# A change to a kernel

A Trainium2 kernel in raw Bass. Each change is traced through the code before it is run; then its result is given, and at the end why.

## The inputs

The reference program's inputs, by name, type and shape:

~~~text
x: float32 [6250, 128]
src: int32 [200000]
dst: int32 [200000]
L0_gnn_W1: float32 [128, 128]
L0_gnn_b1: float32 [128]
L0_gnn_W2: float32 [128, 128]
L0_gnn_b2: float32 [128]
L1_gnn_W_neigh: float32 [128, 128]
L1_gnn_b_neigh: float32 [128]
L1_gnn_W_edge: float32 [128, 256]
L1_gnn_b_edge: float32 [128]
L1_gnn_W_lin: float32 [128, 256]
L1_gnn_b_lin: float32 [128]
~~~

## The kernel

This version passes the check below. Parts that the changes do not touch are left out, as marked.

~~~python
from contextlib import ExitStack
import concourse.bass as bass
from concourse import mybir
P = 128
N_NODES, N_EDGES, D = 6250, 200000, 128
NB = -(-N_NODES // P)
LAST = N_NODES - (NB - 1) * P
G = 4
NG = -(-NB // G)
NBP = NG * G
GC = G * P
CH = 7
NCH = NB // CH
# ... lines 14 to 22 left out
def gnn(nc, x, src, dst, W1, b1, W2, b2, Wn, bn, We, be, Wl, bl, out):
    f32, bf16, i32, u8 = mybir.dt.float32, mybir.dt.bfloat16, mybir.dt.int32, mybir.dt.uint8
# ... lines 25 to 28 left out
    ds = bass.ds
    adj = nc.dram_tensor("adj", (NG, NCH, P, CH, GC), bf16, kind="Internal").ap()
    rows = nc.dram_tensor("slot_rows", (2, NB, NB, P), u8, kind="Internal").ap()
# ... lines 32 to 34 left out
    with ctx:
        def sb(name, shape, dt, c=ctx):
            return c.enter_context(nc.sbuf_tensor(name, shape, dt))
        def ps(name, shape, c):
            return c.enter_context(nc.psum_tensor(name, shape, f32))
        def sem(name):
            return ctx.enter_context(nc.semaphore(name))
        def wait(eng, s, value):
            if not isinstance(value, int) or value > 0:
                eng.wait_ge(s, value)
        xN = sb("xN", [P, NBP, D], f32)
        hT = sb("hT", [P, NBP * P], f32)
        dinvT = sb("dinvT", [P, NBP * P], f32)
        tab = sb("tab", [P, NB, 2, NB], bf16)
# ... lines 49 to 70 stand in the diff
            idS = sb("idS", [P, NT], bf16, c0)
            idD = sb("idD", [P, NT], bf16, c0)
            iotaS = sb("iotaS", [P, NB, WIN], bf16, c0)
            iotaR = sb("iotaR", [P, P, WIN], bf16, c0)
            dbase = sb("dbase", [P, NB], f32, c0)
            c1 = ExitStack()
            with c1:
# ... lines 78 to 89 left out
                s_pre, s_edge, s_w, s_x, s_b = (sem(n) for n in ("s_pre", "s_edge", "s_w", "s_x", "s_b"))
                s_const, s_dvec, s_col, s_colps, s_colout = (
                    sem(n) for n in ("s_const", "s_dvec", "s_col", "s_colps", "s_colout"))
                s_wt, s_wtout, s_win, s_w2, s_w2out = (
                    sem(n) for n in ("s_wt", "s_wtout", "s_win", "s_w2", "s_w2out"))
                s_pool = sem("s_pool")
                with nc.Block() as block:
# ... lines 97 to 113 left out
                    def _(act):
# ... lines 115 to 127 left out
                        for t, (w, scale) in enumerate(((W12, 1.0), (W22, 2.0), (ber, 1.0))):
                            nc.scalar.activation(w[:, :], pW[0][:, t * D:(t + 1) * D], ACT.Copy,
                                                 scale=scale).then_inc(s_w2out, 1)
# ... lines 131 to 157 left out
                    def _(dve):
                        nc.vector.memset(eD[:, FULL_G, :], PAD_DST).then_inc(s_pre, 1)
                        nc.vector.memset(eS[:, FULL_G, :], 0).then_inc(s_pre, 1)
                        nc.vector.memset(xN[:, NB - 1:NBP, :], 0.0).then_inc(s_pre, 1)
                        dve.wait_ge(s_const, 7)
                        nc.vector.tensor_copy(idCol[:, :], idColF[:, :]).then_inc(s_dvec, 1)
# ... lines 164 to 174 left out
                        nc.vector.scalar_tensor_tensor(out=keyR[:, :, :], in0=blkD[:, :, :], scalar=float(NB),
                                                       in1=blkS[:, :, :], op0=ALU.mult,
                                                       op1=ALU.add).then_inc(s_dvec, 1)
# ... lines 178 to 180 left out
                        nc.vector.tensor_scalar(blkS[:, :, :].bitcast(f32), eS[:, :, :], 1.0, None,
                                                ALU.add).then_inc(s_dvec, 1)
                        nc.vector.tensor_scalar(blkD[:, :, :].bitcast(f32), eD[:, :, :], 1.0, None,
                                                ALU.add).then_inc(s_dvec, 1)
# ... lines 185 to 189 left out
                        nc.vector.tensor_reduce(lessN[:, :], less[:, :, :], axis=AX.X,
                                                op=ALU.add).then_inc(s_dvec, 1)
# ... lines 192 to 196 left out
                                nc.vector.tensor_copy(t[:, g * P:g * P + k],
                                                      pT[n % 4][:, 0:k]).then_inc(s_colout, 1)
                                n += 1
# ... lines 200 to 206 stand in the diff
                    @block.tensor
                    def _(pe):
                        pe.wait_ge(s_const, 4)
                        pe.wait_ge(s_w, 5 * 16)
                        for t, k in enumerate((0, 3, 4)):
                            nc.tensor.transpose(pW[t][:, 0:D], wld[:, k, :], ident[:, :]).then_inc(s_wt, 1)
                        pe.wait_ge(s_wtout, 3)
                        pe.wait_ge(s_b, 8 * 16)
                        nc.tensor.matmul(pW[0][:, 0:D], wld[:, 1, :], Wl2T[:, :], start=True, stop=True)
                        nc.tensor.matmul(pW[0][:, D:2 * D], wld[:, 2, :], Wl2T[:, :], start=True, stop=True)
                        nc.tensor.matmul(pW[0][:, 2 * D:3 * D], bec[:, 0:1].to_broadcast([P, P]), Wl2T[:, :],
                                         start=True, stop=True).then_inc(s_w2, 1)
                        n = 0
                        for t, r in enumerate((keyR[:, :, :], blkS[:, :, :].bitcast(f32),
                                               blkD[:, :, :].bitcast(f32))):
                            pe.wait_ge(s_dvec, 10)
                            for g in range(0, EG, 4):
                                if n >= 4:
                                    pe.wait_ge(s_colout, n - 3)
                                for k in range(min(4, EG - g)):
                                    last = nc.tensor.transpose(pT[n % 4][:, k * P:(k + 1) * P], r[:, g + k, :],
                                                               ident[:, :])
                                last.then_inc(s_colps, 1)
# ... lines 230 to 391 left out
                        def leave(b, p):
                            act.wait_ge(q_bkt, b + 1)
                            nc.scalar.activation(cntB[:, ds(b, 1), :], pB[:, 0:NB].unsqueeze(1),
                                                 ACT.Copy).then_inc(q_bktout, 1)
                            act.wait_ge(q_slot, b + 1)
                            nc.scalar.activation(tab[:, ds(b, 1)].rearrange("p o v s -> p (o v s)"),
                                                 pS[p][:, 0:2 * NB], ACT.Copy).then_inc(q_tab, 1)
# ... lines 399 to 415 left out
                        def save(b, p):
                            sp.wait_ge(q_rowout, b + 1)
                            for v in range(2):
                                sp.dma_start(rows[v][:, ds(b, 1), :].rearrange("s o r -> s (o r)"),
                                             rowS[p][v * NB:(v + 1) * NB, :]).then_inc(q_rowdma[p], 16)
# ... lines 421 to 442 left out
                            def add(g, p):
                                dve.wait_ge(n_ht, g + 1)
                                nc.vector.tensor_tensor(
                                    xN[:, ds(g * G, G), :], xN[:, ds(g * G, G), :],
                                    pH[p][:, :].rearrange("p (k d) -> p k d", d=D), ALU.add).then_inc(n_add, 1)
# ... lines 448 to 506 left out
                        def turn(g, p):
                            pe.wait_ge(n_xn, g + 1)
                            wait(pe, n_out, g - 1 + (NG if add_hT else 0))
                            for k in range(G):
                                last = nc.tensor.transpose(pN[p][:, k * P:(k + 1) * P], xn[p][:, k, :],
                                                           ident[:, :])
                            last.then_inc(n_tr, 1)
# ... lines 514 to 535 left out
                        def leave(g, p):
                            act.wait_ge(n_tr, g + 1)
                            nc.scalar.activation(hT[:, ds(g * GC, GC)], pN[p][:, :], ACT.Relu).then_inc(n_out, 1)
# ... lines 539 to 550 left out
            pD = ps("pD", [P, GC], ca)
# ... lines 552 to 564 left out
                    def hot(g, c, p, nj):
                        n = g * NCH + c
                        wait(dve, a_mm, (n - 1) * CH)
                        for j in range(nj):
                            for v in range(2):
                                last = nc.vector.tensor_tensor(
                                    ohe[p][:, j, v], iotaN[:, :, :],
                                    tab[:, ds(g * G + j, 1), v, c * CH:(c + 1) * CH].to_broadcast([P, P, CH]),
                                    ALU.is_equal)
                        last.then_inc(a_oh, 1)
                        if c == 2 and not (isinstance(g, int) and g == 0):
                            degrees(g - 1)
# ... lines 577 to 652 left out
                    def leave(g, c, p, nj):
                        n = g * NCH + c
                        wait(act, a_dma[p], (n - p) * 8)
                        wait(act, a_deg, n - 1)
                        for i in range(CH):
                            act.wait_ge(a_mm, n * CH + i + 1)
                            nc.scalar.activation(blk[p][:, i, 0:nj * P], pA[i][:, 0:nj * P], ACT.Copy,
                                                 accum_out=cntP[:, ds(g, 1), c * CH + i]).then_inc(a_ev, 1)
# ... lines 661 to 674 left out
                    def save(g, c, p, nj):
                        n = g * NCH + c
                        sp.wait_ge(a_ev, (n + 1) * CH)
                        sp.dma_start(adj[ds(g, 1), c, :, :, 0:nj * P].rearrange("o p i n -> (o p) i n"),
                                     blk[p][:, :, 0:nj * P]).then_inc(a_dma[p], 16)
# ... lines 680 to 700 left out
                def each(eng, body):
                    body(0, 0)
                    body(1, 1)
                    with eng.Fori(1, NG // 2) as i:
                        body(i * 2, 0)
                        body(i * 2 + 1, 1)
                    body(NG - 1, 0)
# ... lines 708 to 756 left out
        def gcn_block(name, bias):
            cg = ExitStack()
            with cg:
                ring = sb(name + "_ring", [P, NCH, CH, GC], bf16, cg)
                sc = [sb(f"{name}_sc{i}", [P, GC], f32, cg) for i in range(2)]
                pO = [ps(f"{name}_p{i}", [P, GC], cg) for i in range(2)]
# ... lines 763 to 766 left out
                def each(eng, body):
                    body(0, 0, G)
                    body(1, 1, G)
                    with eng.Fori(1, NG // 2) as i:
                        body(i * 2, 0, G)
                        body(i * 2 + 1, 1, G)
                    body(NG - 1, 0, 1)
                with nc.Block() as block:
# ... lines 775 to 786 left out
                    def _(pe):
                        flag = pe.value_load(ctl[0:1, FLAG:FLAG + 1], min_val=0, max_val=1)
                        def own(g, p, nj, start):
                            for k in range(nj):
                                for part in range(3):
                                    last = nc.tensor.matmul(
                                        pO[p][:, k * P:(k + 1) * P],
                                        gp[:, ds(g * G + k, 1), part, :].rearrange("p o d -> p (o d)"),
                                        identb[:, :], start=start and part == 0, stop=part == 2,
                                        skip_group_check=True)
                            return last
                        def add(g, p, nj):
                            wait(pe, g_sc, g - 1)
                            for c in range(NCH):
                                pe.wait_ge(g_in[c], g * 16 + 16)
                                for i in range(CH):
                                    for part in range(3):
                                        last = nc.tensor.matmul(
# ... lines 805 to 817 left out
                    def _(dve):
                        flag = dve.value_load(ctl[0:1, FLAG:FLAG + 1], min_val=0, max_val=1)
                        def scale(g, p, nj):
                            dve.wait_ge(g_mm, g + 1)
                            wait(dve, g_out, g - 1)
                            nc.vector.tensor_tensor(sc[p][:, 0:nj * P], pO[p][:, 0:nj * P],
                                                    dinvT[:, ds(g * GC, nj * P)], ALU.mult).then_inc(g_sc, 1)
# ... lines 825 to 847 left out
                    def _(act):
                        flag = act.value_load(ctl[0:1, FLAG:FLAG + 1], min_val=0, max_val=1)
                        def leave(g, p, nj):
                            act.wait_ge(g_sc, g + 1)
                            nc.scalar.activation(hT[:, ds(g * GC, nj * P)], sc[p][:, 0:nj * P], ACT.Relu,
                                                 bias=bias[:, 0:1]).then_inc(g_out, 1)
                        with act.If(flag > 0):
                            each(act, leave)
        table_block("t1", W1s)
        gcn_block("g1", b1c)
# ... lines 858 to 878 stand in the diff
                    @block.scalar
                    def _(act):
                        def copy(g, p):
                            wait(act, h_mm, g - 1)
                            nc.scalar.activation(hs[p][:, :], hT[:, ds(g * GC, GC)], ACT.Copy).then_inc(h_hs, 1)
                        def bias(g, p):
                            act.wait_ge(h_mm, g + 1)
                            wait(act, h_y, g - 1)
# ... lines 887 to 896 stand in the diff
                        def two(g):
                            copy(g + 1, 0)
                            bias(g, 1)
# ... lines 900 to 902 left out
                        with act.Fori(1, (NG - 3) // 2) as i:
# ... lines 904 to 907 left out
                    @block.tensor
                    def _(pe):
# ... lines 910 to 930 stand in the diff
                        through(0, 0)
                        def two(g):
# ... lines 933 to 937 left out
                        with pe.Fori(1, (NG - 3) // 2) as i:
                            two(i * 2 + 1)
                        mul(NG - 1, 0)
                        through(NG - 2, 1)
# ... lines 942 to 980 stand in the diff
                            leave(i * 2, 0)
                            leave(i * 2 + 1, 1)
                        leave(NG - 1, 0)
            posT = dinvT
# ... lines 985 to 1017 stand in the diff
                            load(0)
                            with sp.Fori(1, NB) as a:
                                load(a)
# ... lines 1021 to 1088 stand in the diff
                            nc.vector.tensor_copy(hT[:, :], sumT[:, :])
# ... lines 1090 to 1171 stand in the diff
            pO = [ps(f"f_p{i}", [P, GC], ch) for i in range(2)]
            f_in, f_mm, f_cb, f_u2, f_u3, f_dma0, f_dma1 = (
                sem("f_" + n) for n in ("in", "mm", "cb", "u2", "u3", "dma0", "dma1"))
            f_dma = (f_dma0, f_dma1)
            def each(eng, body):
                body(0, 0)
                body(1, 1)
                with eng.Fori(1, NB // 2) as i:
                    body(i * 2, 0)
                    body(i * 2 + 1, 1)
                body(NB - 1, 0)
            with nc.Block() as block:
                @block.scalar
                def _(act):
                    def load(b, p):
                        wait(act, f_mm, b - 1)
                        for k, t in enumerate((posT, hT)):
                            last = nc.scalar.activation(hb[p][:, k, :], t[:, ds(b * P, P)], ACT.Copy)
                        last.then_inc(f_in, 1)
                    each(act, load)
                @block.tensor
                def _(pe):
                    def mul(b, p):
# ... lines 1195 to 1201 stand in the diff
                def _(dve):
                    def leave(b, p):
                        dve.wait_ge(f_mm, b + 1)
                        wait(dve, f_u3, b - 1)
                        nc.vector.scalar_tensor_tensor(out=u2[p][:, :], in0=ber[:, :], scalar=cntN[:, ds(b, 1)],
                                                       in1=pO[p][:, 0:D], op0=ALU.mult,
                                                       op1=ALU.add).then_inc(f_u2, 1)
                        dve.wait_ge(f_u2, b + 1)
                        wait(dve, f_dma[p], (b - p) * 8)
                        nc.vector.scalar_tensor_tensor(out=u3[p][:, :], in0=u2[p][:, :], scalar=rcnt[:, ds(b, 1)],
                                                       in1=xN[:, ds(b, 1), :].rearrange("p o d -> p (o d)"),
                                                       op0=ALU.mult, op1=ALU.add).then_inc(f_u3, 1)
                    each(dve, leave)
                @block.sync
                def _(sp):
                    def save(b, p, n=P):
                        sp.wait_ge(f_u3, b + 1)
                        sp.dma_start(out[ds(b * P, n), :], u3[p][0:n, :]).then_inc(f_dma[p], 16)
# ... lines 1220 to 1241 left out
~~~

## The check

Each version is built for the chip and then run in the instruction-level simulator with its race detector on. The run must end, and the outputs must be finite and agree with the reference within bounds. A version can fail by a data race, a semaphore race, a deadlock, NaN or inf, wrong values, a read of memory that it has not written, or a refusal by the build. The simulator fills memory that was never written with NaN and refuses most reads of bytes that still belong to an earlier tile. The race detector takes semaphore waits and drains, with what follows from them, as order. Queue order serves between TensorE's matmuls and transposes, except in the row-tile case below; on another engine it does not order a compute instruction's write after an earlier compute instruction's read, whatever the distance. It also counts as data races, when nothing orders them, two engines on one PSUM bank and 32-partition quadrant, reads included; two matmuls from different row tiles of one tiling mode into one bank and quadrant; and two Pool instructions in which different Q7 cores both read or both write the same 16 partitions, the cores being counted from each operand's start partition. A wait on an engine's compute instruction covers its earlier compute instructions. Most reads of SBUF or PSUM bytes last written under another tensor's name are refused, padding included.

## Change 1, to the kernel above

~~~diff
--- before.py
+++ after.py
@@ -49,22 +49,22 @@
         cntN = sb("cntN", [P, NB], f32)
         ident = sb("ident", [P, P], f32)
         identb = sb("identb", [P, P], bf16)
-        onesb = sb("onesb", [P, P], bf16)
         onesf = sb("onesf", [P, P], f32)
         iotaN = sb("iotaN", [P, P, CH], bf16)
-        tri = sb("tri", [P, P], bf16)
         idCol = sb("idCol", [P, 1], f32)
         idColF = sb("idColF", [P, 1], i32)
-        W1s, W2s = sb("W1s", [P, D], f32), sb("W2s", [P, D], f32)
-        WnT, Wl1T, Wl2T = (sb(n, [P, D], f32) for n in ("WnT", "Wl1T", "Wl2T"))
-        W12, W22 = sb("W12", [P, D], f32), sb("W22", [P, D], f32)
+        WnT, Wl1T = (sb(n, [P, D], f32) for n in ("WnT", "Wl1T"))
+        Wout = sb("Wout", [P, 4, D], f32)
+        Wl2T, W12, W22, WD = (Wout[:, i, :] for i in range(4))
         b1c, b2c, bec, bnc = (sb(n, [P, 1], f32) for n in ("b1c", "b2c", "bec", "bnc"))
         bnr, blr, ber = (sb(n, [P, D], f32) for n in ("bnr", "blr", "ber"))
         epsC = sb("epsC", [P, 1], f32)
         ctl = sb("ctl", [1, 64], i32)
         FLAG = 60
-        cgp = ExitStack()
-        gp = sb("gp", [P, NBP, 3, D], bf16, cgp)
+        W1s, W2s = sb("W1s", [P, D], f32), sb("W2s", [P, D], f32)
+        onesb = sb("onesb", [P, P], bf16)
+        tri = sb("tri", [P, P], bf16)
+        gp = sb("gp", [P, NBP, 3, D], bf16)
         c0 = ExitStack()
         with c0:
             keyC = sb("keyC", [P, NT], f32, c0)
@@ -200,7 +200,7 @@
                         dve.wait_ge(s_win, 1)
                         nc.vector.tensor_copy(ctl[0:1, 0:NB], pW[1][0:1, 0:NB]).then_inc(s_dvec, 1)
                         dve.wait_ge(s_w2out, 2)
-                        nc.vector.scalar_tensor_tensor(out=W12[:, :], in0=W22[:, :], scalar=-0.5, in1=W12[:, :],
+                        nc.vector.scalar_tensor_tensor(out=WD[:, :], in0=W22[:, :], scalar=-0.5, in1=W12[:, :],
                                                        op0=ALU.mult, op1=ALU.add).then_inc(s_dvec, 1)
                         dve.wait_ge(s_dvec, 14)
                         dve.wait_ge(s_colout, n)
@@ -858,21 +858,21 @@
         table_block("t2", W2s)
         gcn_block("g2", b2c)
         norm_block("n2", True)
-        cgp.close()
         ch = ExitStack()
         with ch:
-            hp = sb("hp", [P, NBP, 2, D], f32r, ch)
             cnt1 = sb("cnt1", [P, NBP], f32, ch)
+            has = sb("has", [P, NBP], f32, ch)
             rcnt = sb("rcnt", [P, NBP], f32, ch)
             ci = ExitStack()
             with ci:
                 hs, hv, hw, zt = ([sb(f"h_{n}{i}", [P, GC], f32, ci) for i in range(2)]
                                   for n in ("hs", "hv", "hw", "zt"))
-                pG, pF, pZ, pY = ([ps(f"h_{n}{i}", [P, GC], ci) for i in range(2)]
-                                  for n in ("pg", "pf", "pz", "py"))
-                (h_c, h_hs, h_mm, h_y, h_v, h_hi, h_lo, h_t, h_t2, h_z, h_zz, h_w, h_ww) = (
-                    sem("h_" + n) for n in ("c", "hs", "mm", "y", "v", "hi", "lo", "t", "t2", "z", "zz", "w",
-                                            "ww"))
+                pF = [ps(f"h_pf{i}", [P, GC], ci) for i in range(2)]
+                pG, pZ = ps("h_pg", [P, GC], ci), ps("h_pz", [P, GC], ci)
+                pY = [ps(f"h_py{i}", [P, G, 2, D], ci) for i in range(2)]
+                (h_c, h_hs, h_mm, h_y, h_v, h_hi, h_rem, h_mid, h_lo, h_t, h_t2, h_z, h_zz, h_w) = (
+                    sem("h_" + n) for n in ("c", "hs", "mm", "y", "v", "hi", "rem", "mid", "lo", "t", "t2", "z",
+                                            "zz", "w"))
                 def four(t):
                     return t.rearrange("p (k d) -> p k d", d=D)
                 with nc.Block() as block:
@@ -887,10 +887,13 @@
                             nc.scalar.activation(hw[p][:, :], pF[p][:, :], ACT.Identity,
                                                  bias=bnc[:, 0:1]).then_inc(h_t, 1)
                             act.wait_ge(h_v, g + 1)
-                            nc.scalar.activation(hp[:, ds(g * G, G), 0, :], four(hv[p][:, :]),
+                            nc.scalar.activation(gp[:, ds(g * G, G), 0, :], four(hv[p][:, :]),
                                                  ACT.Copy).then_inc(h_hi, 1)
                             act.wait_ge(h_t, g + 1)
                             nc.scalar.activation(hT[:, ds(g * GC, GC)], hw[p][:, :], ACT.Copy).then_inc(h_t2, 1)
+                            act.wait_ge(h_rem, g + 1)
+                            nc.scalar.activation(gp[:, ds(g * G, G), 1, :], four(hv[p][:, :]),
+                                                 ACT.Copy).then_inc(h_mid, 1)
                         copy(0, 0)
                         copy(1, 1)
                         bias(0, 0)
@@ -910,21 +913,21 @@
                         def mul(g, p):
                             pe.wait_ge(h_hs, g + 1)
                             wait(pe, h_t, g - 1)
-                            wait(pe, h_v, g - 1)
-                            wait(pe, h_z, g - 1)
+                            wait(pe, h_v, g)
+                            wait(pe, h_z, g)
                             nc.tensor.matmul(pF[p][:, :], WnT[:, :], hs[p][:, :], start=True, stop=True)
                             for k in range(G):
                                 for o, W in ((pG, WnT), (pZ, Wl1T)):
-                                    last = nc.tensor.matmul(o[p][:, k * D:(k + 1) * D],
+                                    last = nc.tensor.matmul(o[:, k * D:(k + 1) * D],
                                                             hs[p][:, k * P:(k + 1) * P], W[:, :],
                                                             start=True, stop=True)
                             last.then_inc(h_mm, 1)
                         def through(g, p):
                             pe.wait_ge(h_t, g + 1)
-                            wait(pe, h_w, g - 1)
+                            wait(pe, h_w, 2 * g - 2)
                             for k in range(G):
-                                last = nc.tensor.matmul(pY[p][:, k * D:(k + 1) * D], hw[p][:, k * P:(k + 1) * P],
-                                                        Wl2T[:, :], start=True, stop=True)
+                                last = nc.tensor.matmul(pY[p][:, k, :, :], hw[p][:, k * P:(k + 1) * P],
+                                                        Wout[:, 0:2, :], start=True, stop=True)
                             last.then_inc(h_y, 1)
                         mul(0, 0)
                         mul(1, 1)
@@ -942,39 +945,48 @@
                         through(NG - 1, 0)
                     @block.vector
                     def _(dve):
-                        nc.vector.memset(cnt1[:, :], 1.0).then_inc(h_c, 1)
+                        nc.vector.memset(cnt1[:, :], 0.0).then_inc(h_c, 1)
                         dve.wait_ge(h_c, 1)
-                        nc.vector.tensor_scalar(cnt1[:, 0:NB], cntN[:, :], 1.0, None, ALU.max).then_inc(h_c, 1)
+                        nc.vector.tensor_copy(cnt1[:, 0:NB], cntN[:, :]).then_inc(h_c, 1)
                         dve.wait_ge(h_c, 2)
+                        nc.vector.tensor_scalar(has[:, :], cnt1[:, :], 1.0, None, ALU.min).then_inc(h_c, 1)
+                        dve.wait_ge(h_c, 3)
+                        nc.vector.tensor_scalar(cnt1[:, :], cnt1[:, :], 1.0, None, ALU.max).then_inc(h_c, 1)
+                        dve.wait_ge(h_c, 4)
                         nc.vector.reciprocal(rcnt[:, :], cnt1[:, :]).then_inc(h_c, 1)
-                        dve.wait_ge(h_c, 3)
+                        dve.wait_ge(h_c, 5)
+                        def add(g, p):
+                            nc.vector.tensor_tensor(xN[:, ds(g * G, G), :], xN[:, ds(g * G, G), :],
+                                                    four(zt[p][:, :]), ALU.add).then_inc(h_zz, 1)
                         def leave(g, p):
                             dve.wait_ge(h_mm, g + 1)
-                            wait(dve, h_hi, g - 1)
+                            wait(dve, h_mid, g - 1)
                             wait(dve, h_lo, g - 1)
-                            nc.vector.tensor_tensor(four(hv[p][:, :]), four(pG[p][:, :]),
+                            nc.vector.tensor_tensor(four(hv[p][:, :]), four(pG[:, :]),
                                                     bnr[:, :].unsqueeze(1).to_broadcast([P, G, D]),
                                                     ALU.add).then_inc(h_v, 1)
-                            wait(dve, h_zz, g - 1)
-                            nc.vector.tensor_tensor(four(zt[p][:, :]), four(pZ[p][:, :]),
+                            wait(dve, h_zz, 3 * g - 3)
+                            nc.vector.tensor_tensor(four(zt[p][:, :]), four(pZ[:, :]),
                                                     blr[:, :].unsqueeze(1).to_broadcast([P, G, D]),
                                                     ALU.add).then_inc(h_z, 1)
                             dve.wait_ge(h_z, g + 1)
-                            wait(dve, h_ww, g - 1)
-                            nc.vector.tensor_tensor(xN[:, ds(g * G, G), :], xN[:, ds(g * G, G), :],
-                                                    four(zt[p][:, :]), ALU.add).then_inc(h_zz, 1)
+                            add(g, p)
                             dve.wait_ge(h_hi, g + 1)
-                            nc.vector.tensor_tensor(hp[:, ds(g * G, G), 1, :], four(hv[p][:, :]),
-                                                    hp[:, ds(g * G, G), 0, :].bitcast(f32),
-                                                    ALU.subtract).then_inc(h_lo, 1)
+                            dve.wait_ge(h_v, g + 1)
+                            nc.vector.tensor_tensor(four(hv[p][:, :]), four(hv[p][:, :]),
+                                                    gp[:, ds(g * G, G), 0, :], ALU.subtract).then_inc(h_rem, 1)
                             dve.wait_ge(h_y, g + 1)
-                            dve.wait_ge(h_zz, g + 1)
-                            nc.vector.tensor_tensor(four(zt[p][:, :]), four(pY[p][:, :]),
-                                                    rcnt[:, ds(g * G, G)].unsqueeze(2).to_broadcast([P, G, D]),
-                                                    ALU.mult).then_inc(h_w, 1)
-                            dve.wait_ge(h_w, g + 1)
-                            nc.vector.tensor_tensor(xN[:, ds(g * G, G), :], xN[:, ds(g * G, G), :],
-                                                    four(zt[p][:, :]), ALU.add).then_inc(h_ww, 1)
+                            for k, f in enumerate((rcnt, has)):
+                                dve.wait_ge(h_zz, 3 * g + k + 1)
+                                nc.vector.tensor_tensor(four(zt[p][:, :]), pY[p][:, :, k, :],
+                                                        f[:, ds(g * G, G)].unsqueeze(2).to_broadcast([P, G, D]),
+                                                        ALU.mult).then_inc(h_w, 1)
+                                dve.wait_ge(h_w, 2 * g + k + 1)
+                                add(g, p)
+                            dve.wait_ge(h_mid, g + 1)
+                            dve.wait_ge(h_rem, g + 1)
+                            nc.vector.tensor_tensor(gp[:, ds(g * G, G), 2, :], four(hv[p][:, :]),
+                                                    gp[:, ds(g * G, G), 1, :], ALU.subtract).then_inc(h_lo, 1)
                         leave(0, 0)
                         leave(1, 1)
                         with dve.Fori(1, NG // 2) as i:
@@ -985,33 +997,38 @@
             cr = ExitStack()
             with cr:
                 COLS = CH * P
-                NU = 2 * NCH
-                UN = (4, 3)
                 sumT = sb("sumT", [P, NBP * P], f32, cr)
-                idr = [sumT[:, :].bitcast(u8)[:, c * 2 * COLS:(c + 1) * 2 * COLS].rearrange(
-                    "p (v n) -> p v n", v=2) for c in range(NCH)]
-                pick = [sb(f"pick{i}", [P, 2, G * P], f32r, cr) for i in range(2)]
-                put = [sb(f"put{i}", [P, P, G], f32r, cr) for i in range(2)]
-                msg = [sb(f"msg{i}", [P, G, 2, 2, D], f32r, cr) for i in range(2)]
-                agg = sb("agg", [P, 2, D], f32, cr)
-                half = sb("half", [P, NB], f32, cr)
-                pE = [ps(f"pE{i}", [P, G, P], cr) for i in range(2)]
-                pH = [ps(f"pH{i}", [P, G, 2, P], cr) for i in range(2)]
+                idr = [sumT[:, :].bitcast(u8)[:, c * 2 * COLS:(c + 1) * 2 * COLS] for c in range(NCH)]
+                agg0 = NCH * 2 * COLS // 4
+                agg = sumT[:, agg0:agg0 + 2 * D].rearrange("p (v d) -> p v d", v=2)
+                dif = sb("dif", [P, 1], f32, cr)
+                pick = [sb(f"pick{i}", [P, 2 * COLS], bf16, cr) for i in range(2)]
+                put = [sb(f"put{i}", [P, P, CH], f32r, cr) for i in range(2)]
+                msg = [sb(f"msg{i}", [P, CH, 2, 2, D], f32r, cr) for i in range(2)]
+                nega = [sb(f"nega{i}", [P, 3, D], bf16, cr) for i in range(2)]
+                pD = [ps(f"pD{i}", [P, 2 * G, P], cr) for i in range(2)]
                 pAg = ps("pAg", [P, 2, D], cr)
                 pTr = ps("pTr", [P, 2, P], cr)
                 e_in = [sem(f"e_in{c}") for c in range(NCH)]
-                (e_pick, e_put, e_gath, e_pos, e_low, e_b, e_sum, e_agg, e_tr, e_out, e_own, e_half) = (
-                    sem("e_" + n) for n in ("pick", "put", "gath", "pos", "low", "b", "sum", "agg", "tr", "out",
-                                            "own", "half"))
+                e_pick, e_put, e_neg, e_gath, e_hi, e_low, e_sum, e_agg, e_tr, e_out = (
+                    sem("e_" + n) for n in ("pick", "put", "neg", "gath", "hi", "low", "sum", "agg", "tr", "out"))
+                def each(eng, body):
+                    body(0, 0, True, False)
+                    body(1, 1, False, False)
+                    with eng.Fori(1, NB // 2) as i:
+                        body(i * 2, 0, False, False)
+                        body(i * 2 + 1, 1, False, False)
+                    body(NB - 1, 0, False, True)
                 with nc.Block() as block:
                     @block.sync
                     def _(sp):
                         flag = sp.value_load(ctl[0:1, FLAG:FLAG + 1], min_val=0, max_val=1)
                         def load(a):
                             for c in range(NCH):
-                                wait(sp, e_pick, (a - 1) * NU + 2 * c + 2)
+                                wait(sp, e_pick, (a - 1) * NCH + c + 1)
                                 for v in range(2):
-                                    sp.dma_start(idr[c][:, v, :], rows[v][ds(a, 1), c * CH:(c + 1) * CH, :]
+                                    sp.dma_start(idr[c][:, v * COLS:(v + 1) * COLS],
+                                                 rows[v][ds(a, 1), c * CH:(c + 1) * CH, :]
                                                  .rearrange("o b r -> (o b r)").partition_broadcast(P)
                                                  ).then_inc(e_in[c], 16)
                         with sp.If(flag > 0):
@@ -1021,68 +1038,58 @@
                     @block.vector
                     def _(dve):
                         flag = dve.value_load(ctl[0:1, FLAG:FLAG + 1], min_val=0, max_val=1)
-                        def hot(a, u):
-                            c, n, p = u // 2, UN[u % 2], u % 2
-                            if u % 2 == 0:
-                                dve.wait_ge(e_in[c], a * 32 + 32)
-                            wait(dve, e_gath, a * NU + u - 1)
-                            o = (u % 2) * UN[0] * P
-                            nc.vector.tensor_scalar(pick[p][:, 0, 0:n * P], idr[c][:, 0, o:o + n * P],
-                                                    idCol[:, 0:1], -1.0, ALU.is_equal, ALU.mult)
-                            nc.vector.tensor_scalar(pick[p][:, 1, 0:n * P], idr[c][:, 1, o:o + n * P],
-                                                    idCol[:, 0:1], None, ALU.is_equal).then_inc(e_pick, 1)
-                            wait(dve, e_sum, a * NU + u - 1)
-                            b0 = c * CH + (u % 2) * UN[0]
+                        def one_hot_nodes(a, c, q):
+                            p = (q + c) % 2
+                            dve.wait_ge(e_in[c], a * 32 + 32)
+                            wait(dve, e_gath, a * NCH + c - 1)
+                            nc.vector.tensor_scalar(pick[p][:, :], idr[c], idCol[:, 0:1], None,
+                                                    ALU.is_equal).then_inc(e_pick, 1)
+                        def one_hot_slots(a, c, q):
+                            p = (q + c) % 2
+                            wait(dve, e_sum, a * NCH + c - 1)
                             nc.vector.tensor_tensor(
-                                put[p][:, :, 0:n], iotaN[:, :, 0:n],
-                                tab[:, b0:b0 + n, 0, ds(a, 1)].rearrange("p b o -> p (b o)").unsqueeze(1)
-                                .to_broadcast([P, P, n]), ALU.is_equal).then_inc(e_put, 1)
-                        def low(a, u):
-                            n, p = UN[u % 2], u % 2
-                            dve.wait_ge(e_pos, a * NU + u + 1)
+                                put[p][:, :, :], iotaN[:, :, :],
+                                tab[:, c * CH:(c + 1) * CH, 0, ds(a, 1)].rearrange("p b o -> p (b o)")
+                                .unsqueeze(1).to_broadcast([P, P, CH]), ALU.is_equal).then_inc(e_put, 1)
+                        def low(a, c, q):
+                            p = (q + c) % 2
+                            dve.wait_ge(e_hi, (a * NCH + c) * 2 + 1)
+                            nc.vector.tensor_tensor(msg[p][:, :, 1, 1, :], pD[p][:, 0:CH, :],
+                                                    msg[p][:, :, 0, 1, :].bitcast(f32),
+                                                    ALU.subtract).then_inc(e_low, 1)
+                            dve.wait_ge(e_hi, (a * NCH + c) * 2 + 2)
                             nc.vector.scalar_tensor_tensor(
-                                out=msg[p][:, 0:n, 1, 0, :], in0=pE[p][:, 0:n, :], scalar=0.0,
-                                in1=msg[p][:, 0:n, 0, 0, :].bitcast(f32), op0=ALU.max,
+                                out=msg[p][:, :, 1, 0, :], in0=pD[p][:, 0:CH, :], scalar=0.0,
+                                in1=msg[p][:, :, 0, 0, :].bitcast(f32), op0=ALU.max,
                                 op1=ALU.subtract).then_inc(e_low, 1)
-                        def own(a):
-                            dve.wait_ge(e_agg, a + 1)
-                            for t in range(2):
-                                wait(dve, e_own, a * 2 + t)
-                                nc.vector.scalar_tensor_tensor(
-                                    out=agg[:, 0, :], in0=hp[:, ds(a, 1), t, :].rearrange("p o d -> p (o d)")
-                                    .bitcast(f32), scalar=half[:, ds(a, 1)], in1=agg[:, 0, :],
-                                    op0=ALU.mult, op1=ALU.add).then_inc(e_own, 1)
-                        def block_of(a):
-                            hot(a, 0)
-                            for u in range(NU):
-                                if u + 1 < NU:
-                                    hot(a, u + 1)
-                                if u == 0 and not isinstance(a, int):
-                                    own(a - 1)
-                                low(a, u)
-                        nc.vector.tensor_scalar(half[:, :], cntN[:, :], 0.5, None, ALU.mult).then_inc(e_half, 1)
-                        dve.wait_ge(e_half, 1)
+                        def block_of(a, q, first, last):
+                            def ahead(make, c):
+                                if c < NCH:
+                                    make(a, c, q)
+                                elif not last:
+                                    make(a + 1, c - NCH, 1 - q)
+                            if first:
+                                one_hot_nodes(0, 0, 0)
+                                one_hot_nodes(0, 1, 0)
+                                one_hot_slots(0, 0, 0)
+                            for c in range(NCH):
+                                low(a, c, q)
+                                ahead(one_hot_nodes, c + 2)
+                                ahead(one_hot_slots, c + 1)
                         with dve.If(flag > 0):
-                            block_of(0)
-                            with dve.Fori(1, NB) as a:
-                                block_of(a)
-                            own(NB - 1)
+                            each(dve, block_of)
                         with dve.Else():
                             nc.vector.memset(posT[:, :], 0.0)
                             nc.vector.memset(sumT[:, :], 0.0)
                             dve.drain()
-                            d1 = agg[:, 0, 0:1]
                             with dve.Fori(0, N_EDGES) as e:
                                 s = dve.value_load(src1[0:1, ds(e, 1)], min_val=0, max_val=N_NODES - 1)
                                 d = dve.value_load(dst1[0:1, ds(e, 1)], min_val=0, max_val=N_NODES - 1)
-                                nc.vector.tensor_tensor(d1, hT[:, ds(d, 1)], hT[:, ds(s, 1)], ALU.subtract)
-                                nc.vector.scalar_tensor_tensor(out=posT[:, ds(s, 1)], in0=hT[:, ds(s, 1)],
-                                                               scalar=0.5, in1=posT[:, ds(s, 1)],
-                                                               op0=ALU.mult, op1=ALU.add)
-                                nc.vector.tensor_tensor(sumT[:, ds(s, 1)], sumT[:, ds(s, 1)], hT[:, ds(d, 1)],
-                                                        ALU.add)
+                                nc.vector.tensor_tensor(dif[:, :], hT[:, ds(d, 1)], hT[:, ds(s, 1)],
+                                                        ALU.subtract)
                                 dve.drain()
-                                nc.vector.scalar_tensor_tensor(out=posT[:, ds(s, 1)], in0=d1, scalar=0.0,
+                                nc.vector.tensor_tensor(sumT[:, ds(s, 1)], sumT[:, ds(s, 1)], dif[:, :], ALU.add)
+                                nc.vector.scalar_tensor_tensor(out=posT[:, ds(s, 1)], in0=dif[:, :], scalar=0.0,
                                                                in1=posT[:, ds(s, 1)], op0=ALU.max,
                                                                op1=ALU.add)
                                 dve.drain()
@@ -1090,82 +1097,95 @@
                     @block.tensor
                     def _(pe):
                         flag = pe.value_load(ctl[0:1, FLAG:FLAG + 1], min_val=0, max_val=1)
-                        def gather(a, u):
-                            c, n, p = u // 2, UN[u % 2], u % 2
-                            pe.wait_ge(e_pick, a * NU + u + 1)
-                            wait(pe, e_low, a * NU + u - 1)
-                            wait(pe, e_b, a * NU + u - 1)
-                            b0 = c * CH + (u % 2) * UN[0]
-                            for k in range(n):
-                                minus_a, b = (pick[p][:, v, k * P:(k + 1) * P] for v in range(2))
-                                for t in range(2):
-                                    nc.tensor.matmul(pE[p][:, k, :], minus_a, hp[:, ds(a, 1), t, :].rearrange(
-                                        "p o d -> p (o d)"), start=t == 0, stop=False)
-                                for t in range(2):
-                                    nc.tensor.matmul(pE[p][:, k, :], b, hp[:, b0 + k, t, :],
-                                                     start=False, stop=t == 1)
-                                last = nc.tensor.matmul(pH[p][:, k, :, :], b, hp[:, b0 + k, :, :],
-                                                        start=True, stop=True)
+                        def gather(a, c, q):
+                            p = (q + c) % 2
+                            pe.wait_ge(e_pick, a * NCH + c + 1)
+                            wait(pe, e_low, (a * NCH + c - 1) * 2)
+                            if c == 0:
+                                pe.wait_ge(e_neg, a + 1)
+                            for k in range(CH):
+                                for t in range(3):
+                                    nc.tensor.matmul(pD[p][:, k, :], pick[p][:, k * P:(k + 1) * P],
+                                                     nega[q][:, t, :], start=t == 0, stop=False)
+                                for t in range(3):
+                                    last = nc.tensor.matmul(pD[p][:, k, :],
+                                                            pick[p][:, COLS + k * P:COLS + (k + 1) * P],
+                                                            gp[:, c * CH + k, t, :], start=False, stop=t == 2)
                             last.then_inc(e_gath, 1)
-                        def total(a, u):
-                            n, p = UN[u % 2], u % 2
-                            pe.wait_ge(e_put, a * NU + u + 1)
-                            pe.wait_ge(e_b, a * NU + u + 1)
-                            pe.wait_ge(e_low, a * NU + u + 1)
-                            if u == 0:
+                        def total(a, c, q):
+                            p = (q + c) % 2
+                            pe.wait_ge(e_put, a * NCH + c + 1)
+                            pe.wait_ge(e_hi, (a * NCH + c + 1) * 2)
+                            pe.wait_ge(e_low, (a * NCH + c + 1) * 2)
+                            if c == 0:
                                 wait(pe, e_agg, a)
-                            for k in range(n):
+                            for k in range(CH):
                                 for t in range(2):
                                     last = nc.tensor.matmul(
                                         pAg[:, :, :], put[p][:, :, k], msg[p][:, k, t, :, :],
-                                        start=u == 0 and k == 0 and t == 0,
-                                        stop=u == NU - 1 and k == n - 1 and t == 1)
+                                        start=c == 0 and k == 0 and t == 0,
+                                        stop=c == NCH - 1 and k == CH - 1 and t == 1)
                             last.then_inc(e_sum, 1)
                         def turn(a):
                             pe.wait_ge(e_agg, a + 1)
-                            pe.wait_ge(e_own, 2 * a + 2)
-                            wait(pe, e_out, a)
+                            wait(pe, e_out, a * 2)
                             for v in range(2):
                                 last = nc.tensor.transpose(pTr[:, v, :], agg[:, v, :], ident[:, :])
                             last.then_inc(e_tr, 1)
-                        def block_of(a):
-                            gather(a, 0)
-                            for u in range(NU):
-                                if u + 1 < NU:
-                                    gather(a, u + 1)
-                                total(a, u)
-                                if u == 0 and not isinstance(a, int):
+                        def block_of(a, q, first, last):
+                            if first:
+                                gather(0, 0, 0)
+                            for c in range(NCH):
+                                if c + 1 < NCH:
+                                    gather(a, c + 1, q)
+                                elif not last:
+                                    gather(a + 1, 0, 1 - q)
+                                total(a, c, q)
+                                if c == 1 and not first:
                                     turn(a - 1)
+                            if last:
+                                turn(a)
                         with pe.If(flag > 0):
-                            block_of(0)
-                            with pe.Fori(1, NB) as a:
-                                block_of(a)
-                            turn(NB - 1)
+                            each(pe, block_of)
                     @block.scalar
                     def _(act):
                         flag = act.value_load(ctl[0:1, FLAG:FLAG + 1], min_val=0, max_val=1)
+                        def negate(a, q):
+                            wait(act, e_sum, (a - 1) * NCH)
+                            nc.scalar.activation(nega[q][:, :, :], gp[:, ds(a, 1), :, :].rearrange(
+                                "p o t d -> p (o t) d"), ACT.Copy, scale=-1.0).then_inc(e_neg, 1)
+                        def first_parts(a, c, q):
+                            p = (q + c) % 2
+                            act.wait_ge(e_gath, a * NCH + c + 1)
+                            wait(act, e_sum, a * NCH + c - 1)
+                            nc.scalar.activation(msg[p][:, :, 0, 1, :], pD[p][:, 0:CH, :],
+                                                 ACT.Copy).then_inc(e_hi, 1)
+                            nc.scalar.activation(msg[p][:, :, 0, 0, :], pD[p][:, 0:CH, :],
+                                                 ACT.Relu).then_inc(e_hi, 1)
+                        def sums(a):
+                            act.wait_ge(e_sum, (a + 1) * NCH)
+                            wait(act, e_tr, a)
+                            nc.scalar.activation(agg[:, :, :], pAg[:, :, :], ACT.Copy).then_inc(e_agg, 1)
                         def save(a):
                             act.wait_ge(e_tr, a + 1)
-                            nc.scalar.activation(posT[:, ds(a * P, P)], pTr[:, 0, :], ACT.Copy)
+                            nc.scalar.activation(posT[:, ds(a * P, P)], pTr[:, 0, :], ACT.Copy).then_inc(e_out, 1)
                             nc.scalar.activation(hT[:, ds(a * P, P)], pTr[:, 1, :], ACT.Copy).then_inc(e_out, 1)
-                        def leave(a):
-                            for u in range(NU):
-                                if u == 2 and not isinstance(a, int):
+                        def block_of(a, q, first, last):
+                            if first:
+                                negate(0, 0)
+                            for c in range(NCH):
+                                first_parts(a, c, q)
+                                if c == 0 and not first:
+                                    sums(a - 1)
+                                if c == 2 and not first:
                                     save(a - 1)
-                                n, p = UN[u % 2], u % 2
-                                act.wait_ge(e_gath, a * NU + u + 1)
-                                wait(act, e_sum, a * NU + u - 1)
-                                nc.scalar.activation(msg[p][:, 0:n, 0, 0, :], pE[p][:, 0:n, :],
-                                                     ACT.Relu).then_inc(e_pos, 1)
-                                nc.scalar.activation(msg[p][:, 0:n, :, 1, :], pH[p][:, 0:n, :, :],
-                                                     ACT.Copy).then_inc(e_b, 1)
-                            act.wait_ge(e_sum, (a + 1) * NU)
-                            nc.scalar.activation(agg[:, :, :], pAg[:, :, :], ACT.Copy).then_inc(e_agg, 1)
+                                if c == 3 and not last:
+                                    negate(a + 1, 1 - q)
+                            if last:
+                                sums(a)
+                                save(a)
                         with act.If(flag > 0):
-                            leave(0)
-                            with act.Fori(1, NB) as a:
-                                leave(a)
-                            save(NB - 1)
+                            each(act, block_of)
             hb = [sb(f"f_hb{i}", [P, 2, P], f32, ch) for i in range(2)]
             u2, u3 = ([sb(f"f_{n}{i}", [P, D], f32, ch) for i in range(2)] for n in ("v", "w"))
             cb = [sb(f"f_cb{i}", [P, D], f32, ch) for i in range(2)]
@@ -1195,7 +1215,7 @@
                         pe.wait_ge(f_in, b + 1)
                         wait(pe, f_u2, b - 1)
                         nc.tensor.matmul(pO[p][:, 0:D], hb[p][:, 0, :], W22[:, :], start=True, stop=False)
-                        nc.tensor.matmul(pO[p][:, 0:D], hb[p][:, 1, :], W12[:, :], start=False,
+                        nc.tensor.matmul(pO[p][:, 0:D], hb[p][:, 1, :], WD[:, :], start=False,
                                          stop=True).then_inc(f_mm, 1)
                     each(pe, mul)
                 @block.vector
~~~

### Trace

1. Hunks in diff order, without judgement.
   - Persistent tensors: `Wl2T, W12, W22, WD` become slices of `Wout`; `gp` stays open to the end; `W1s`, `W2s`, `onesb`, `tri` move.
   - Setup on DVE: the combined weight goes to `WD`, so `W12` keeps its own value.
   - Node phase: `hp` goes, `has` comes; `pG` and `pZ` become single; `pY` becomes two banks each; `h_rem` and `h_mid` are new, `h_ww` goes.
   - Node phase ACT, PE, DVE: a three-part bf16 split is written into `gp`; `through` uses `Wout[:, 0:2, :]`; waits change.
   - Edge phase tensors: `idr` and `agg` are views of `sumT`; `pick`, `put`, `msg`, `nega`, `pD` are new or resized; `e_hi`, `e_neg` replace `e_pos`, `e_b`, `e_own`, `e_half`.
   - Edge phase SP, DVE, fallback, PE, ACT: rewritten per chunk of 7 blocks with parity `p = (q + c) % 2`.
   - Final matmul: `W12` becomes `WD`.

2. Is the algebra kept? The old result was pos·W22 + 0.5·cnt·h_a·W22 + Σh_d·(W12 − 0.5·W22). With Σh_d = S + cnt·h_a, where S is the sum of differences, it becomes pos·W22 + S·WD + cnt·h_a·W12. After division by the count, the last term is `has`·h_a·W12, which is `pY[..., 1, :]` multiplied by `has`. The new form matches.

3. Is there SBUF room in the edge phase? The three node tensors take 3·26624 = 79872; `tab` 9604; `cntN` 196; `ident`, `identb`, `onesf` 1280; `iotaN` 1792; the two id columns 8; `WnT`, `Wl1T` 1024; `Wout` 2048; biases 16; `bnr`, `blr`, `ber` 1536; `epsC` 4; `ctl` 256; `W1s`, `W2s` 1024; `onesb`, `tri` 512. That is 99172. `gp` adds 39936 and the three count tensors 624, giving 139732. The phase adds `sumT` 26624, `dif` 4, `pick` 7168, `put` 7168, `msg` 28672 and `nega` 1536, which is 71172. The total is 210904 bytes, against about 212992 (the Trainium skill's SBUF page gives about 208 KiB usable). Padding of each small tensor to 32 bytes adds under 400 bytes. It fits; earlier phases grow by the 512 bytes of `WD` only.

4. PSUM in the node phase: `pF` 2 banks, `pG` 1, `pZ` 1, `pY` 2·2 = 4, so 8 exactly. Each `pY[p][:, k, :, :]` is 1 KiB inside one bank. The edge phase has `pD` at 2·2 banks plus `pAg` and `pTr`, at most 6.

5. Single `pG` and `pZ`: can `mul(1)` overwrite them before DVE has read group 0? `wait(pe, h_v, g)` and `wait(pe, h_z, g)` demand 1 and 1, which `leave(0)` posts after both reads. For the middle trip g=6, both counts must be 6, meaning groups 0 to 5 are read. Those posts precede DVE's `h_y` wait, so no cycle arises.

6. The split chain for one group: `h_v` → ACT posts `h_hi` → DVE subtracts in place and posts `h_rem` → ACT posts `h_mid` → DVE posts `h_lo`. DVE reaches `h_rem` before waiting for `h_y`, so ACT's wait on `h_rem` does not block `through`. Reuse of `hv[p]` is guarded by `h_mid` and `h_lo` at g−1. For `zt`, three adds per group make 3g−3 the finish of group g−2. `pY` reuse asks `h_w` 2g−2, also group g−2.

7. Are the `sumT` views safe? `idr` covers 7·1792 = 12544 bytes; `agg0` is 3136 floats and `agg` ends at 3392 of 6656. They are disjoint and carry one tensor's name. `load(a)` waits for `e_pick` (a−1)·7 + c + 1, the last reader of that chunk.

8. Parity: 7 chunks per block is odd, so for q = a mod 2, `p` is (7a + c) mod 2, an alternation across the block boundary. With n = 7a + c, `gather` n waits for `e_low` ≥ 2(n−1), the end of `low` n−2, which used the same `pD`. `nega[1-q]` at c = 3 waits for `e_sum` 7a, after all gathers of block a−1. No fault here.

9. Each k accumulates six matmuls in `pD`, with `start` on the first and `stop` on the sixth. The groups in a bank follow one another, so a bank-wide clear meets only finished groups.

10. Who reads `pD[p]` once it is gathered? ACT in `first_parts`, n = 0: `nc.scalar.activation(msg[p][:, :, 0, 1, :], pD[p][:, 0:CH, :], ACT.Copy).then_inc(e_hi, 1)`, and then, with no wait between, the `ACT.Relu` reading the same `pD[p]` and incrementing `e_hi` again. DVE in `low`, n = 0: `dve.wait_ge(e_hi, (a * NCH + c) * 2 + 1)` asks for 1, and then the subtraction reads `pD[p][:, 0:CH, :]`.

11. Does anything hold the subtraction until the Relu has finished? Count 1 arrives when the Copy completes. The Relu posts count 2, which DVE waits for only after issuing the subtraction. The Relu waits on nothing from DVE. Both read all of `pD0`, the same two banks and all four quadrants. DVE's `one_hot` waits concern `e_in`, `e_gath` and `e_sum`, none of which follows this Relu.

12. Does it matter that both are reads? The PSUM page of the Trainium skill names a ScalarE read with a VectorE read on one bank and quadrant as a collision, with wrong data possible, and the check counts reads. The old code's early `low` read `pE` after its Relu, while ACT went on to `pH`; those were different banks. The middle trip a=20, c=3 has n=143, asks 287 and races the Relu that posts 288; the last, n=342, does likewise. The second `low` is safe: it waits for 2n + 2.

13. Remaining places. `sums` reads `pAg` after all of the block's `e_sum`, and PE restarts it only after `e_agg`. `turn` waits for `e_out` 2a, matching two increments in `save`. The fallback drains between dependent operations. These close.

14. Weighing: the unordered ACT and DVE reads of `pD` occur on every chunk of the flagged path, and no semaphore order separates them whatever the timing. Arithmetic, space and progress hold on the printed lines. The forecast is a data race on the `pD` PSUM banks, first met at chunk 0 of block 0.

Verdict before the run: it fails with a data race (chance of passing: 4 in 100).

### Result

The version failed with a data race.

~~~text
PsumBankConflict: PSUM bank conflict (core 0): DVE READ(pD0) and the earlier Activation READ(pD0) both use PSUM bank 0, partitions 0-31, and nothing orders them: the earlier instruction is Activation instruction #1003 and engine DVE is only synchronized with Activation instructions through #1002.
Prior Instruction I-13666 : ACT Activation out=[dt.float32r@msg0_set:[[3584, 128], [512, 7], [1, 128]]] in=[dt.float32@pD0_set:[[1024, 128], [1, 896]], 0, 1, 0] func=ActivationFunctionType.Relu  update:S[e_hi]++1
Current Instruction I-10792 : DVE TensorTensor wait:S[e_hi]>=1 out=[dt.float32r@msg0_set+384:[[3584, 128], [512, 7], [1, 128]]] in=[dt.float32@pD0_set:[[1024, 128], [1, 896]], dt.float32@msg0_set+128:[[3584, 128], [512, 7], [1, 128]]] op=AluOpType.subtract  update:S[e_low]++1
~~~

## Trying a fix

Steps 10 to 12 found it: the DVE `ALU.subtract` of `low`, released at `S[e_hi]>=1` (#1002), against Activation's `Relu` (#1003), both reading `pD0` in bank 0, partitions 0-31. The first wait must count both ACT reads.

~~~diff
--- before.py
+++ after.py
@@ -1054,5 +1054,5 @@
                         def low(a, c, q):
                             p = (q + c) % 2
-                            dve.wait_ge(e_hi, (a * NCH + c) * 2 + 1)
+                            dve.wait_ge(e_hi, (a * NCH + c) * 2 + 2)
                             nc.vector.tensor_tensor(msg[p][:, :, 1, 1, :], pD[p][:, 0:CH, :],
                                                     msg[p][:, :, 0, 1, :].bitcast(f32),
~~~

With n = 7a + c, count 2n + 2 comes only from the Relu, so both DVE reads of `pD[p]` follow both ACT reads. ACT's next chunk uses the other `pD`. No cycle arises: the Relu waits on nothing from `low` n, and `total` n needs both counts anyway. The second wait becomes redundant but harmless. No space changes. The remaining risk is a later fault in the edge phase or the final block that the stop at chunk 0 hid. Chance of passing: 86 in 100.

The patched version passed the check.

The run confirms that the one raised count orders the DVE subtraction after the Relu and that nothing later in the check failed; the patched version was not run on a chip. It cures the fault, giving up the overlap of Relu and first subtraction. "The first wait must count both ACT reads" is too strong: a wait before the Relu for `e_low` to reach 2n + 1 would also separate the reads.

## Why change 1 failed

The deciding rule is in the check and in the PSUM page of the Trainium skill: two engines on one bank and quadrant collide, reads included. Before the change, `low` waited for `e_pos`, which the Relu of `pE` itself posted.

A run on a chip could go wrong when the reads overlap: the page measured such reads raising the error and mostly returning wrong data. This kernel on a chip: not run.

The trace in hindsight. The forecast was right. Steps 10 to 12 decided it, and the message bears them out. The recount agrees: chunk index 143 asks for 287 while its Relu posts 288, the last index is 342, and seven blocks of 512 bytes are 3584 bytes, so two banks. The space sum of 210904 bytes also adds up. Step 11 overstates one point: the reads take seven of the eight blocks of `pD0`, not all of it, though they still touch both banks. Step 3 is wrong that every earlier phase grows by 512 bytes: the node phase gives up the 53248 bytes of `hp` for the 39936 of `gp` and the 208 of `has`, and so it shrinks even with `WD`. Step 3 counts only tensors in printed lines.

To carry over. When one engine accesses a PSUM bank more than once and posts a count after each access, check that another engine's wait on an earlier count does not let it access that bank and quadrant during a later access. ScalarE and VectorE reads of one bank and quadrant collide too.
